# A change to a kernel

A Trainium2 kernel in raw Bass. Each change is traced through the code before it is run; then its result is given, and at the end why.

## The inputs

From the reference program:

~~~python
kernel_name = 'mk_decoder_postln_d1_seqx_r8_d62d4e'
~~~

The reference program's inputs, by name, type and shape:

~~~text
x: float32 [64, 128, 128]
ctx_768: float32 [64, 77, 96]
L0_attn_attention_mask: float32 [4, 128]
L0_attn_rel_embeddings: float32 [64, 128]
L0_attn_Wq: float32 [128, 128]
L0_attn_bq: float32 [128]
L0_attn_Wk: float32 [128, 128]
L0_attn_bk: float32 [128]
L0_attn_Wv: float32 [128, 128]
L0_attn_bv: float32 [128]
L0_attn_Wo: float32 [128, 128]
L0_attn_bo: float32 [128]
L0_attn_ln_scale: float32 [128]
L0_attn_ln_bias: float32 [128]
L0_xattn_W_d2v: float32 [128, 96]
L0_xattn_b_d2v: float32 [128]
L0_xattn_W_img: float32 [128, 128]
L0_xattn_b_img: float32 [128]
L0_xattn_W_txt: float32 [128, 128]
L0_xattn_b_txt: float32 [128]
L0_xattn_W_att0: float32 [64, 128]
L0_xattn_b_att0: float32 [64]
L0_xattn_W_att1: float32 [64, 128]
L0_xattn_b_att1: float32 [64]
L0_xattn_W_f1: float32 [512, 256]
L0_xattn_b_f1: float32 [512]
L0_xattn_W_f2: float32 [128, 512]
L0_xattn_b_f2: float32 [128]
L0_ffn_Wg: float32 [4, 128, 4]
L0_ffn_bg: float32 [4, 4]
L0_ffn_W1: float32 [4, 128, 512]
L0_ffn_b1: float32 [4, 512]
L0_ffn_W2: float32 [4, 512, 128]
L0_ffn_b2: float32 [4, 128]
~~~

## The kernel

This version passes the check below. Parts that the changes do not touch are left out, as marked.

~~~python
import math
from contextlib import ExitStack
import numpy as np
import concourse.bass as bass
from concourse import mybir
F32 = mybir.dt.float32
F16 = mybir.dt.float16
BF16 = mybir.dt.bfloat16
ALU = mybir.AluOpType
ACT = mybir.ActivationFunctionType
AX_X = mybir.AxisListType.X
AX_XY = mybir.AxisListType.XY
RMAX = bass.bass_isa.ReduceOp.max
P = 128
B, S, H = 64, 128, 128
NB = 4
NBLK = B // NB
TOK = NB * S
NH = 16
DH = H // NH
SPAN = 32
MAX_REL = 64
ATT_SCALE = -1.0 / math.sqrt(3.0 * DH)
HG = 4
UNITS = NB * NH // HG
UPB = NH // HG
NG = NH // HG
K3 = 3 * HG * DH
WIN = 2 * S - 1
ROWX = 2 * NG * 2 * NB
RPC = TOK // ROWX
CHUNKS = S // RPC
TILES = 4 * NG
TAIL = CHUNKS // 2
C2P_MID, P2C_MID = 47, 17
CONSTS, TAB, BUILT = 21, 10, 4
DVE_CHUNKS = tuple((c, 1) for c in range(CHUNKS) if c % 4 != 3)
ACT_CHUNKS = tuple((c, f) for c in range(CHUNKS) for f in range(2) if (c, f) not in DVE_CHUNKS)
HALVES = ((0, 0), (0, 1), (1, 0))
def by_act(c):
    return sum(1 for k, f in ACT_CHUNKS if k <= c)
def by_dve(c):
    return sum(1 for k, f in DVE_CHUNKS if k <= c)
def row_x(kind, g, j, b):
    return ((kind * NG + g) * 2 + j) * NB + b
class Count:
    def __init__(self, sem, per, credit=0):
        self.sem, self.per, self.credit = sem, per, credit
    def at(self, i, n):
        return i * self.per + (n + self.credit)
def position_buckets():
    mid = SPAN // 2
    r = np.arange(-(S - 1), S)
    def bucket(rel):
        size = np.where(np.abs(rel) < mid, mid - 1, np.abs(rel)).astype(np.float64)
        log = np.ceil(np.round(np.log(size / mid) / math.log((MAX_REL - 1) / mid) * (mid - 1), 5)) + mid
        return np.where(size <= mid, size, log * np.sign(rel)).astype(int)
    c2p = np.clip(bucket(r) + SPAN, 0, 2 * SPAN - 1)
    p2c = np.clip(-bucket(-r) + SPAN, 0, 2 * SPAN - 1)
    return c2p, p2c
def runs(column):
    out, at = [], 0
    while at < len(column):
        end = at
        while end < len(column) and column[end] == column[at]:
            end += 1
        out.append((at, end - at, int(column[at])))
        at = end
    return out
def hold(eng, spare, sem, value):
    eng.wait_ge(sem, value)
    eng.sem_inc(spare, 1)
def identity(pool, tile, n, done, first):
    pool.memset(tile, 0.0).then_inc(done, 1)
    pool.wait_ge(done, first + 1)
    pool.affine_select(out=tile, in_=tile, compare_op=ALU.not_equal, fill=1.0, base=0,
                       pattern=[[-1, n]], channel_multiplier=1).then_inc(done, 1)
def bin_of(bucket):
    if bucket >= 3 * SPAN // 2:
        return bucket - SPAN
    return bucket if bucket < SPAN // 2 else None
def attention_stage(nc, held, dr, X):
    with ExitStack() as ctx:
        def sb(name, shape, dt=F32):
            return ctx.enter_context(nc.sbuf_tensor("a_" + name, shape, dt))
        def bank(name, dt=F32):
            return ctx.enter_context(nc.psum_tensor("a_" + name, [P, 512], dt))
        def sem(name):
            return held.enter_context(nc.semaphore("a_" + name))
        Wq, Wk, Wv, Wo = (sb(n, [P, H]) for n in ("Wq", "Wk", "Wv", "Wo"))
        bq, bk = sb("bq", [P, 1]), sb("bk", [P, 1])
        bkS = sb("bkS", [K3, NG])
        bv_all, bo_all, scale_all, bias_all = (sb(n, [P, H]) for n in ("bv_all", "bo_all", "scale_all", "bias_all"))
        ident = sb("ident", [P, P])
        half = sb("half", [P, NB])
        window = sb("window", [P, WIN], F16)
        table = sb("table", [P, NG, 2, 2, P], F16)
        low_rows = sb("low_rows", [P, 1])
        group_mask = sb("group_mask", [P, HG])
        XB = sb("XB", [P, NB, H])
        xT = sb("xT", [P, S, NB])
        QH, QL, KH, KL = (sb(n, [P, TOK], F16) for n in ("QH", "QL", "KH", "KL"))
        QN, KN = (sb(n, [P, NG, S, NB], F16) for n in ("QN", "KN"))
        QS = sb("QS", [P, NG, NB, S], F16)
        KD = sb("KD", [P, NG, HG, NB, S], F16)
        HM = sb("HM", [P, 2, TOK], F16)
        AB = sb("AB", [P, S, 2, NG, 2, NB], F16)
        POS = sb("POS", [P, 2, ROWX, S])
        VN = sb("VN", [P, NB, NH, DH])
        V = sb("V", [P, NB, NH, DH + 1])
        T = sb("T", [P, 3, HG, S])
        nm = sb("nm", [P, 3, HG])
        E = sb("E", [P, 3, HG, S])
        ET = sb("ET", [P, 3, HG, S])
        rs = sb("rs", [P, 2, NH])
        On = sb("On", [P, 2, H])
        OT = sb("OT", [P, 2, S])
        XO, XL, R = (sb(n, [P, NB, H]) for n in ("XO", "XL", "R"))
        st = sb("st", [P, NB, 6])
        mv = sb("mv", [P, NB, 2])
        rstd = sb("rstd", [P, NB])
        flat = POS[:, :, :, :].rearrange("p f x r -> p (f x r)")
        rel, relT, pos = flat[0:2 * SPAN, 0:H], flat[:, 128:192], flat[:, 192:256]
        WkS = flat[:, 256:640].rearrange("p (g n) -> p g n", g=NG)
        PK = flat[0:K3, 640:896].rearrange("p (g n) -> p g n", g=NG)
        D = flat[0:K3, 896:1152].rearrange("p (g k n) -> p g k n", g=NG, k=2)
        c32 = flat[0:K3, 1152:1160].rearrange("p (k g) -> p k g", k=2)
        rows3 = flat[:, 1160:1172].rearrange("p (a g) -> p a g", a=3)
        col4 = flat[:, 1172:1300].rearrange("p (a n) -> p a n", a=4)
        onecol = flat[:, 1300:1332]
        term = flat[:, 1332:1335]
        flat16 = AB[:, :, :, :, :, :].rearrange("p s k g j b -> p (s k g j b)")
        Dh = flat16[0:K3, 0:256].rearrange("p (g k n) -> p g k n", g=NG, k=2)
        DS = flat16[0:K3, 256:512].rearrange("p (g k n) -> p g k n", g=NG, k=2)
        ch = flat16[0:K3, 512:520].rearrange("p (k g) -> p k g", k=2)
        cs = flat16[0:K3, 520:528].rearrange("p (k g) -> p k g", k=2)
        PS = flat16[0:K3, 1024:2048].rearrange("p (k g n) -> p k g n", k=2, g=NG)
        bh = flat16[:, 2048:4096].rearrange("p (n c) -> p n c", n=4)
        bG = [bank("G0"), bank("G1")]
        bS = [bank("S0"), bank("S1")]
        bE = [bank("E0"), bank("E1")]
        bO = bank("O")
        bM = bank("M")
        loaded, consts = sem("loaded"), sem("consts")
        tab_ps, tab, built = sem("tab_ps"), sem("tab"), sem("built")
        xb, xT_ps, xT_ok, v_ps, vn_ok, v_ok, kd_ok = (
            Count(sem(n), 1) for n in ("xb", "xT_ps", "xT_ok", "v_ps", "vn_ok", "v_ok", "kd_ok"))
        qk_ps, hi_ok, lo_ok = (Count(sem(n), 2) for n in ("qk_ps", "hi_ok", "lo_ok"))
        qn_in, kn_in = Count(sem("qn_in"), 16 * 3 * NG), Count(sem("kn_in"), 16 * 3 * NG)
        a_ps, hm_ok = Count(sem("a_ps"), TILES), Count(sem("hm_ok"), TILES)
        ab_ok = Count(sem("ab_ok"), TILES, credit=2)
        g_ps = Count(sem("g_ps"), CHUNKS)
        ga_ok = Count(sem("ga_ok"), len(ACT_CHUNKS))
        gd_ok = Count(sem("gd_ok"), len(DVE_CHUNKS))
        s_ps = Count(sem("s_ps"), UNITS)
        t_ok = Count(sem("t_ok"), UNITS, credit=2)
        e_ok = Count(sem("e_ok"), UNITS, credit=3)
        et_ps = Count(sem("et_ps"), UNITS, credit=3)
        et_ok = Count(sem("et_ok"), UNITS, credit=2)
        pv = Count(sem("pv"), UNITS, credit=3)
        rs_ok = Count(sem("rs_ok"), NB)
        on_ok = Count(sem("on_ok"), NB, credit=1)
        ot_ps = Count(sem("ot_ps"), NB, credit=2)
        ot_ok = Count(sem("ot_ok"), NB)
        w_ps = Count(sem("w_ps"), NB, credit=2)
        x_ok = Count(sem("x_ok"), 2)
        r_ok = Count(sem("r_ok"), 1, credit=1)
        link_s = Count(sem("link"), 7, credit=1)
        var_ok = Count(sem("var_ok"), 2)
        rstd_ok = Count(sem("rstd_ok"), 2)
        spare_pool, spare_dve, spare_sp = sem("spare_pool"), sem("spare_dve"), sem("spare_sp")
        block = ctx.enter_context(nc.Block())
        c2p_col, p2c_col = position_buckets()
        loads = [(dr["rel"], rel), (dr["Wk"], Wk[:, :]), (dr["bk"].rearrange("(p a) -> p a", a=1), bk[:, :])]
        loads += [(dr["bk"].rearrange("(g p) -> p g", g=NG), bkS[32 * a:32 * a + 32, :]) for a in range(3)]
        loads += [(dr["bq"].rearrange("(p a) -> p a", a=1), bq[:, :]), (dr["Wq"], Wq[:, :]), (dr["Wv"], Wv[:, :]),
                  (dr["bv"].rearrange("(a n) -> a n", a=1).to_broadcast([P, H]), bv_all[:, :])]
        late = [(dr["x"].rearrange("b s h -> s b h"), X[:, 0:B, :]), (dr["Wo"], Wo[:, :]),
                (dr["bo"].rearrange("(a n) -> a n", a=1).to_broadcast([P, H]), bo_all[:, :]),
                (dr["ln_scale"].rearrange("(a n) -> a n", a=1).to_broadcast([P, H]), scale_all[:, :]),
                (dr["ln_bias"].rearrange("(a n) -> a n", a=1).to_broadcast([P, H]), bias_all[:, :])]
        EARLY, LOADS = 16 * len(loads), 16 * (len(loads) + len(late))
        @block.sync
        def _(sp):
            def stack_queries(i, nxt):
                if nxt:
                    hold(sp, spare_sp, a_ps.sem, a_ps.at(i, TILES))
                    hold(sp, spare_sp, kd_ok.sem, kd_ok.at(i, 1))
                hold(sp, spare_sp, lo_ok.sem, lo_ok.at(i, 2 * nxt + 1))
                for g in range(NG):
                    for a, src in enumerate((QH, QH, QL)):
                        sp.dma_start(QN[32 * a:32 * a + 32, g, :, :].rearrange("p s b -> p (s b)"),
                                     src[32 * g:32 * g + 32, :]).then_inc(qn_in.sem, 16)
            def stack_keys(i, nxt):
                hold(sp, spare_sp, lo_ok.sem, lo_ok.at(i, 2 * nxt + 2))
                for g in range(NG):
                    for a, src in enumerate((KH, KL, KH)):
                        sp.dma_start(KN[32 * a:32 * a + 32, g, :, :].rearrange("p s b -> p (s b)"),
                                     src[32 * g:32 * g + 32, :]).then_inc(kn_in.sem, 16)
            with nc.allow_non_contiguous_dma(reason="bias columns, once"):
                for src, dst in loads + late:
                    sp.dma_start(dst, src).then_inc(loaded, 16)
            stack_queries(0, 0)
            stack_keys(0, 0)
            with sp.Fori(0, NBLK) as i:
                stack_queries(i, 1)
                stack_keys(i, 1)
        @block.gpsimd
        def _(pool):
            def copy_block(i, nxt):
                if nxt:
                    hold(pool, spare_pool, xT_ps.sem, xT_ps.at(i, 1))
                at = (i + 1) * NB if nxt else 0
                pool.tensor_copy(XB[:, :, :], X[:, bass.ds(at, NB), :]).then_inc(xb.sem, 1)
            def residuals(i):
                hold(pool, spare_pool, link_s.sem, link_s.at(i, 0))
                for vec, dst in ((bo_all, XO), (bias_all, XL)):
                    pool.tensor_tensor(dst[:, :, :], X[:, bass.ds(i * NB, NB), :],
                                       vec[:, :].rearrange("p (a h) -> p a h", a=1).to_broadcast([P, NB, H]),
                                       ALU.add).then_inc(x_ok.sem, 1)
            def spread_keys(i, nxt):
                if nxt:
                    hold(pool, spare_pool, s_ps.sem, s_ps.at(i, UNITS))
                hold(pool, spare_pool, qn_in.sem, qn_in.at(i, qn_in.per * (1 + nxt)))
                hold(pool, spare_pool, kn_in.sem, kn_in.at(i, kn_in.per * (1 + nxt)))
                pool.tensor_copy(QS[:, :, :, :], QN[:, :, :, :].rearrange("p g s b -> p g b s"))
                for h in range(HG):
                    last = pool.tensor_scalar(KD[:, :, h, :, :], KN[:, :, :, :].rearrange("p g s b -> p g b s"),
                                              group_mask[:, h:h + 1], 1.0, ALU.mult, ALU.mult)
                last.then_inc(kd_ok.sem, 1)
            def values_out(i, nxt):
                if nxt:
                    hold(pool, spare_pool, pv.sem, pv.at(i, UNITS))
                hold(pool, spare_pool, vn_ok.sem, vn_ok.at(i, 1 + nxt))
                pool.tensor_copy(V[:, :, :, 0:DH], VN[:, :, :, :]).then_inc(v_ok.sem, 1)
            n = 2
            def const(ins):
                nonlocal n
                n += 1
                ins.then_inc(consts, 1)
                pool.wait_ge(consts, n)
            identity(pool, ident[:, :], P, consts, 0)
            const(pool.memset(rows3, 1.0))
            const(pool.memset(col4, 0.0))
            const(pool.affine_select(out=rows3, in_=rows3, compare_op=ALU.is_ge, fill=0.0, base=0,
                                     pattern=[[-32, 3], [-DH, HG]], channel_multiplier=1))
            const(pool.affine_select(out=rows3, in_=rows3, compare_op=ALU.is_ge, fill=0.0, base=DH - 1,
                                     pattern=[[32, 3], [DH, HG]], channel_multiplier=-1))
# ... lines 249 to 262 left out
            const(pool.memset(V[:, :, :, DH:DH + 1], 1.0))
            const(pool.memset(X[:, B:B + NB, :], 0.0))
            const(pool.memset(half[:, :], -0.5))
            assert n == CONSTS
            pool.wait_ge(loaded, LOADS)
            copy_block(0, 0)
            pool.wait_ge(built, BUILT)
            spread_keys(0, 0)
            values_out(0, 0)
            with pool.Fori(0, NBLK) as i:
                copy_block(i, 1)
                residuals(i)
                spread_keys(i, 1)
                values_out(i, 1)
                for n in range(2):
                    pool.wait_ge(var_ok.sem, var_ok.at(i, n + 1))
                    pool.tensor_tensor(rstd[:, :], rstd[:, :], half[:, :], ALU.pow).then_inc(rstd_ok.sem, 1)
        @block.tensor
        def _(pe):
            def transposes(i, nxt):
                pe.wait_ge(xb.sem, xb.at(i, 1 + nxt))
                if nxt:
                    pe.wait_ge(r_ok.sem, r_ok.at(i, 0))
                for b in range(NB):
                    last = pe.transpose(bM[:, b * S:(b + 1) * S], XB[:, b, :], ident[:, :])
                last.then_inc(xT_ps.sem, 1)
            def project_qk(i, nxt):
                pe.wait_ge(xT_ok.sem, xT_ok.at(i, 1 + nxt))
                pe.matmul(bG[0][:, :], Wq[:, :], xT[:, ::-1, :], start=True, stop=True).then_inc(qk_ps.sem, 1)
                pe.matmul(bG[1][:, :], Wk[:, :], xT[:, :, :], start=True, stop=True).then_inc(qk_ps.sem, 1)
            def project_v(i, nxt):
                for b in range(NB):
                    last = pe.matmul(bM[:, b * S:(b + 1) * S], xT[:, :, b], Wv[:, :], start=True, stop=True)
                last.then_inc(v_ps.sem, 1)
            def bucket_tile(i, nxt, n):
                kind, g, j = n // (2 * NG), n // 2 % NG, n % 2
                if n < 2:
                    pe.wait_ge(lo_ok.sem, lo_ok.at(i, 2 * nxt + n + 1))
                else:
                    pe.wait_ge(ab_ok.sem, ab_ok.at(i, TILES * nxt + n - 1))
                if n == 0:
                    pe.wait_ge(qn_in.sem, qn_in.at(i, qn_in.per * (1 + nxt)))
                if n == 2 * NG:
                    pe.wait_ge(kn_in.sem, kn_in.at(i, kn_in.per * (1 + nxt)))
                pe.matmul(bG[n % 2][:, :], table[:, g, kind, j, :], (QN, KN)[kind][:, g, :, :],
                          start=True, stop=True).then_inc(a_ps.sem, 1)
            def position_chunk(i, nxt, c):
                banks = (bG, bS)[c % 2]
                if c == 0:
                    pe.wait_ge(ab_ok.sem, ab_ok.at(i, TILES * (1 + nxt)))
                if c == 1 and nxt:
                    pe.wait_ge(t_ok.sem, t_ok.at(i, UNITS))
                if c >= 2:
                    pe.wait_ge(ga_ok.sem, ga_ok.at(i, ga_ok.per * nxt + by_act(c - 2)))
                    pe.wait_ge(gd_ok.sem, gd_ok.at(i, gd_ok.per * nxt + by_dve(c - 2)))
                for r in range(RPC):
                    at = c * RPC + r
                    for f in range(2):
                        last = pe.matmul(banks[f][:, r * ROWX:(r + 1) * ROWX], window[64 * f:64 * f + 64, at:at + S],
                                         AB[64 * f:64 * f + 64, at, :, :, :, :], start=True, stop=True)
                last.then_inc(g_ps.sem, 1)
            def scores(i, u):
                b, g = u // UPB, u % UPB
                pe.wait_ge(t_ok.sem, t_ok.at(i, u - 1))
                dst = bS[u % 2]
                pe.matmul(dst[:, :], QS[0:K3, g, b, :], KD[0:K3, g, :, b, :], start=True, stop=False,
                          skip_group_check=True)
                for h in range(HG):
                    last = pe.matmul(dst[:, h * S:(h + 1) * S], POS[:, h // 2, row_x(0, g, h % 2, b), :], ident[:, :],
                                     start=False, stop=h == HG - 1, is_transpose=True, skip_group_check=True)
                last.then_inc(s_ps.sem, 1)
            def exp_transposes(i, w):
                pe.wait_ge(e_ok.sem, e_ok.at(i, w + 1))
                pe.wait_ge(et_ok.sem, et_ok.at(i, w - 1))
                for h in range(HG):
                    last = pe.transpose(bE[w % 2][:, h * S:(h + 1) * S], E[:, w % 3, h, :], ident[:, :])
                last.then_inc(et_ps.sem, 1)
            def weighted_values(i, w):
                b, g = w // UPB, w % UPB
                pe.wait_ge(et_ok.sem, et_ok.at(i, w + 1))
                if g == 0:
                    pe.wait_ge(on_ok.sem, on_ok.at(i, b))
                    if b == 0:
                        pe.wait_ge(v_ok.sem, v_ok.at(i, 1))
                for h in range(HG):
                    at = (g * HG + h) * (DH + 1)
                    last = pe.matmul(bO[:, at:at + DH + 1], ET[:, w % 3, h, :], V[:, b, g * HG + h, :],
                                     start=True, stop=True)
                last.then_inc(pv.sem, 1)
            def out_transpose(i, b):
                pe.wait_ge(on_ok.sem, on_ok.at(i, b + 1))
                if b == 0:
                    pe.wait_ge(vn_ok.sem, vn_ok.at(i, 2))
                pe.transpose(bM[:, b * S:(b + 1) * S], On[:, b % 2, :], ident[:, :]).then_inc(ot_ps.sem, 1)
            def out_project(i, b):
                pe.wait_ge(ot_ok.sem, ot_ok.at(i, b + 1))
                pe.matmul(bM[:, b * H:(b + 1) * H], OT[:, b % 2, :], Wo[:, :], start=True, stop=True)\
                    .then_inc(w_ps.sem, 1)
            pe.wait_ge(consts, CONSTS)
            pe.wait_ge(loaded, LOADS)
            pe.sem_inc(et_ps.sem, et_ps.credit)
            pe.sem_inc(pv.sem, pv.credit)
            pe.sem_inc(ot_ps.sem, ot_ps.credit)
            pe.sem_inc(w_ps.sem, w_ps.credit)
            pe.transpose(bO[:, 0:2 * SPAN], rel, ident[0:2 * SPAN, 0:2 * SPAN]).then_inc(tab_ps, 1)
            transposes(0, 0)
            pe.wait_ge(tab, 2)
            pe.matmul(bO[:, 64:64 + 2 * SPAN], Wk[:, :], relT, start=True, stop=True)
            for g in range(NG):
                last = pe.matmul(bE[0][0:K3, g * 64:(g + 1) * 64], WkS[:, g, :], relT, start=True, stop=True)
            last.then_inc(tab_ps, 1)
            pe.wait_ge(tab, 5)
            project_qk(0, 0)
            project_v(0, 0)
            pe.wait_ge(tab, TAB)
            for n in range(2 * NG):
                kind, g = n // NG, n % NG
                last = pe.matmul((bS + bE)[n // 2][:, n % 2 * 256:n % 2 * 256 + 256], PS[:, kind, g, :],
                                 table[0:K3, g, kind, :, :], start=True, stop=True)
            last.then_inc(tab_ps, 1)
            pe.wait_ge(built, BUILT)
            for n in range(TILES):
                bucket_tile(0, 0, n)
            for c in range(CHUNKS):
                position_chunk(0, 0, c)
            with pe.Fori(0, NBLK) as i:
                pe.wait_ge(ga_ok.sem, ga_ok.at(i, ga_ok.per))
                pe.wait_ge(gd_ok.sem, gd_ok.at(i, gd_ok.per))
                pe.wait_ge(kd_ok.sem, kd_ok.at(i, 1))
                for u in range(UNITS + TAIL):
                    if u < UNITS:
                        scores(i, u)
                    if 0 <= u - 2 < UNITS:
                        exp_transposes(i, u - 2)
                    if 0 <= u - 4 < UNITS:
                        weighted_values(i, u - 4)
                    if u == 0:
                        transposes(i, 1)
                    if u == 1:
                        project_qk(i, 1)
                    if u == 2:
                        project_v(i, 1)
                    for n in range(2 * (u - 6), 2 * (u - 6) + 2):
                        if 0 <= n < TILES:
                            bucket_tile(i, 1, n)
                    if u >= 8 and (u - 8) % UPB == 0:
                        out_transpose(i, (u - 8) // UPB)
                    if u >= 9 and (u - 9) % UPB == 0:
                        out_project(i, (u - 9) // UPB)
                    if u >= UNITS:
                        for c in (2 * (u - UNITS), 2 * (u - UNITS) + 1):
                            position_chunk(i, 1, c)
        def spread_rows(banks, c, f):
            return (POS[:, f, :, c * RPC:(c + 1) * RPC],
                    banks[c % 2][f][:, :].rearrange("p (r x) -> p x r", x=ROWX))
        @block.scalar
        def _(act):
            def x_columns(i, nxt):
                act.wait_ge(xT_ps.sem, xT_ps.at(i, 1 + nxt))
                act.activation(xT[:, :, :].rearrange("p s b -> p b s"), bM[:, :].rearrange("p (b s) -> p b s", b=NB),
                               ACT.Copy).then_inc(xT_ok.sem, 1)
            def high_half(i, nxt, n):
                act.wait_ge(qk_ps.sem, qk_ps.at(i, 2 * nxt + n + 1))
                if nxt:
                    done = (qn_in, kn_in)[n]
                    act.wait_ge(done.sem, done.at(i, done.per))
                act.activation((QH, KH)[n][:, :], bG[n][:, :], ACT.Identity, bias=(bq, bk)[n][:, :])\
# ... lines 430 to 445 left out
            def exponentials(i, u):
                act.wait_ge(t_ok.sem, t_ok.at(i, u + 1))
                act.wait_ge(et_ps.sem, et_ps.at(i, u - 2))
                for h in range(HG):
                    last = act.activation(E[:, u % 3, h, :], T[:, u % 3, h, :], ACT.Exp, bias=nm[:, u % 3, h:h + 1],
                                          scale=-1.0)
                last.then_inc(e_ok.sem, 1)
            def out_columns(i, b):
                act.wait_ge(ot_ps.sem, ot_ps.at(i, b + 1))
                act.wait_ge(w_ps.sem, w_ps.at(i, b - 1))
                act.activation(OT[:, b % 2, ::-1], bM[:, b * S:(b + 1) * S], ACT.Copy).then_inc(ot_ok.sem, 1)
            act.wait_ge(consts, CONSTS)
            act.wait_ge(loaded, LOADS)
            act.sem_inc(e_ok.sem, e_ok.credit)
            act.sem_inc(et_ok.sem, et_ok.credit)
            x_columns(0, 0)
            act.wait_ge(tab, 5)
            for n in range(2):
                high_half(0, 0, n)
            for n in range(TILES):
                high_rows(0, 0, n)
            for c in range(CHUNKS):
                evacuate(0, 0, c)
            with act.Fori(0, NBLK) as i:
                for u in range(UNITS + TAIL):
                    if u == 0:
                        x_columns(i, 1)
                    if u == 1:
                        high_half(i, 1, 0)
                        high_half(i, 1, 1)
                    if 0 <= u - 3 < UNITS:
                        exp_columns(i, u - 3)
                    for n in range(2 * (u - 6), 2 * (u - 6) + 2):
                        if 0 <= n < TILES:
                            high_rows(i, 1, n)
                    if u < UNITS:
                        exponentials(i, u)
                    if u >= 8 and (u - 8) % UPB == 0:
                        out_columns(i, (u - 8) // UPB)
                    if u >= UNITS:
                        if u == UNITS:
                            act.wait_ge(t_ok.sem, t_ok.at(i, UNITS))
                        for c in (2 * (u - UNITS), 2 * (u - UNITS) + 1):
                            evacuate(i, 1, c)
        @block.vector
        def _(dve):
            def low_half(i, nxt, n):
                dve.wait_ge(hi_ok.sem, hi_ok.at(i, 2 * nxt + n + 1))
                if nxt:
                    done = (qn_in, kn_in)[n]
                    dve.wait_ge(done.sem, done.at(i, done.per))
                dve.scalar_tensor_tensor((QL, KL)[n][:, :], bG[n][:, :], (bq, bk)[n][:, :], (QH, KH)[n][:, :],
                                         ALU.add, ALU.subtract).then_inc(lo_ok.sem, 1)
            def values_in(i, nxt):
                dve.wait_ge(v_ps.sem, v_ps.at(i, 1 + nxt))
                if nxt:
                    dve.wait_ge(v_ok.sem, v_ok.at(i, 1))
                dve.tensor_tensor(VN[:, :, :, :].rearrange("p b h d -> p b (h d)"),
                                  bM[:, :].rearrange("p (b n) -> p b n", b=NB),
                                  bv_all[:, :].rearrange("p (a n) -> p a n", a=1).to_broadcast([P, NB, H]),
                                  ALU.add).then_inc(vn_ok.sem, 1)
            def split_rows(i, nxt, n):
                kind, g, j = n // (2 * NG), n // 2 % NG, n % 2
                dve.wait_ge(hm_ok.sem, hm_ok.at(i, TILES * nxt + n + 1))
                if n == 0 and nxt:
                    dve.wait_ge(g_ps.sem, g_ps.at(i, CHUNKS))
                dve.tensor_tensor(AB[:, :, kind, g, j, :], bG[n % 2][:, :].rearrange("p (s b) -> p s b", b=NB),
                                  HM[:, n % 2, :].rearrange("p (s b) -> p s b", b=NB), ALU.subtract)\
                    .then_inc(ab_ok.sem, 1)
            def evacuate(i, nxt, c):
                for f in range(2):
                    if (c, f) in DVE_CHUNKS:
                        dve.wait_ge(g_ps.sem, g_ps.at(i, CHUNKS * nxt + c + 1))
                        dst, src = spread_rows((bG, bS), c, f)
                        dve.tensor_copy(dst, src).then_inc(gd_ok.sem, 1)
            def add_positions(i, u):
                b, g = u // UPB, u % UPB
                hold(dve, spare_dve, s_ps.sem, s_ps.at(i, u + 1))
                hold(dve, spare_dve, e_ok.sem, e_ok.at(i, u - 2))
                for h in range(HG):
                    last = dve.tensor_tensor_reduce(out=T[:, u % 3, h, :], in0=bS[u % 2][:, h * S:(h + 1) * S],
                                                    in1=POS[:, h // 2, row_x(1, g, h % 2, b), :], scale=1.0,
                                                    scalar=3.0e38, op0=ALU.add, op1=ALU.min,
                                                    accum_out=nm[:, u % 3, h:h + 1])
                last.then_inc(t_ok.sem, 1)
            def softmax_outputs(i, b):
                dve.wait_ge(pv.sem, pv.at(i, UPB * (b + 1)))
                o = bO[:, 0:NH * (DH + 1)].rearrange("p (h e) -> p h e", h=NH)
                dve.reciprocal(rs[:, b % 2, :], o[:, :, DH]).then_inc(rs_ok.sem, 1)
                dve.wait_ge(rs_ok.sem, rs_ok.at(i, b + 1))
                dve.wait_ge(ot_ps.sem, ot_ps.at(i, b - 1))
                dve.tensor_tensor(On[:, b % 2, :].rearrange("p (h d) -> p h d", h=NH), o[:, :, 0:DH],
                                  rs[:, b % 2, :].rearrange("p (h a) -> p h a", a=1).to_broadcast([P, NH, DH]),
                                  ALU.mult).then_inc(on_ok.sem, 1)
            def statistics(i, k, n):
                for b in range(NB):
                    last = dve.bn_stats(st[:, b, :], R[:, b, :])
                last.then_inc(link_s.sem, 1)
                hold(dve, spare_dve, link_s.sem, link_s.at(i, n + 1))
                for b in range(NB):
                    last = dve.bn_aggr(mv[:, b, :], st[:, b, :])
                last.then_inc(link_s.sem, 1)
                dve.wait_ge(link_s.sem, link_s.at(i, n + 2))
                dve.tensor_scalar(rstd[:, :], mv[:, :, 1], (1e-7, 1e-5)[k], None, ALU.add).then_inc(var_ok.sem, 1)
            def output_sum(i):
                dve.wait_ge(w_ps.sem, w_ps.at(i, NB))
                hold(dve, spare_dve, x_ok.sem, x_ok.at(i, 2))
                dve.tensor_tensor(R[:, :, :], bM[:, :].rearrange("p (b h) -> p b h", b=NB), XO[:, :, :],
                                  ALU.add).then_inc(r_ok.sem, 1)
                dve.wait_ge(r_ok.sem, r_ok.at(i, 1))
                statistics(i, 0, 0)
            def first_norm(i):
                for b in range(NB):
                    last = dve.scalar_tensor_tensor(R[:, b, :], R[:, b, :], mv[:, b, 0:1], scale_all[:, :],
                                                    ALU.subtract, ALU.mult)
                last.then_inc(link_s.sem, 1)
                dve.wait_ge(link_s.sem, link_s.at(i, 3))
                dve.wait_ge(rstd_ok.sem, rstd_ok.at(i, 1))
                for b in range(NB):
                    last = dve.scalar_tensor_tensor(R[:, b, :], R[:, b, :], rstd[:, b:b + 1], XL[:, b, :],
                                                    ALU.mult, ALU.add)
                last.then_inc(link_s.sem, 1)
                dve.wait_ge(link_s.sem, link_s.at(i, 4))
                statistics(i, 1, 4)
            def second_norm(i):
                dve.wait_ge(rstd_ok.sem, rstd_ok.at(i, 2))
                for b in range(NB):
                    last = dve.tensor_scalar(X[:, bass.ds(i * NB + b, 1), :], R[:, b, :], mv[:, b, 0:1],
                                             rstd[:, b:b + 1], ALU.subtract, ALU.mult)
                last.then_inc(link_s.sem, 1)
                hold(dve, spare_dve, link_s.sem, link_s.at(i, 7))
            n = 0
            def step(*instructions):
                nonlocal n
                n += 1
                instructions[-1].then_inc(tab, 1)
                dve.wait_ge(tab, n)
            dve.sem_inc(t_ok.sem, t_ok.credit)
            dve.sem_inc(ab_ok.sem, ab_ok.credit)
            dve.sem_inc(on_ok.sem, on_ok.credit)
            dve.sem_inc(r_ok.sem, r_ok.credit)
            dve.sem_inc(link_s.sem, link_s.credit)
            dve.wait_ge(consts, CONSTS)
            dve.wait_ge(loaded, LOADS)
            for a in range(3):
                last = dve.tensor_copy(WkS[:, :, 32 * a:32 * a + 32], Wk[:, :].rearrange("p (g n) -> p g n", g=NG))
            step(last)
            dve.wait_ge(tab_ps, 1)
            step(dve.tensor_copy(relT, bO[:, 0:2 * SPAN]))
            dve.wait_ge(tab_ps, 2)
            dve.tensor_scalar(pos, bO[:, 64:64 + 2 * SPAN], bk[:, :], None, ALU.add)
            for g in range(NG):
                last = dve.tensor_scalar(PK[:, g, :], bE[0][0:K3, g * 64:(g + 1) * 64], bkS[:, g:g + 1], None, ALU.add)
            step(last)
            dve.tensor_scalar(bq[:, :], bq[:, :], pos[:, P2C_MID:P2C_MID + 1], ATT_SCALE, ALU.add, ALU.mult)
            step(dve.tensor_tensor(bk[:, :], bk[:, :], pos[:, C2P_MID:C2P_MID + 1], ALU.add))
            step(dve.tensor_scalar(Wq[:, :], Wq[:, :], ATT_SCALE, None, ALU.mult))
            def centre(bucket, width):
                return PK[:, :, bucket:bucket + 1].to_broadcast([K3, NG, width])
            hs = SPAN // 2
            dve.tensor_tensor(D[:, :, 0, 0:hs], PK[:, :, 0:hs], centre(C2P_MID, hs), ALU.subtract)
            dve.tensor_tensor(D[:, :, 0, hs:], PK[:, :, 3 * hs:], centre(C2P_MID, hs), ALU.subtract)
            dve.tensor_tensor(D[:, :, 1, 0:hs + 1], PK[:, :, 0:hs + 1], centre(P2C_MID, hs + 1), ALU.subtract)
            dve.tensor_tensor(D[:, :, 1, hs + 1:], PK[:, :, 3 * hs + 1:], centre(P2C_MID, hs - 1), ALU.subtract)
            dve.tensor_scalar(c32[:, 0, :], PK[:, :, P2C_MID], -ATT_SCALE, None, ALU.mult)
            step(dve.tensor_scalar(c32[:, 1, :], PK[:, :, C2P_MID], -1.0, None, ALU.mult))
            step(dve.tensor_scalar(D[:, :, 1, :], D[:, :, 1, :], ATT_SCALE, None, ALU.mult))
            dve.tensor_copy(Dh, D)
            dve.tensor_copy(ch, c32)
            dve.tensor_reduce(onecol, col4.rearrange("p a n -> p n a"), AX_X, ALU.add)
            step(dve.tensor_reduce(group_mask[:, :], rows3.rearrange("p a g -> p g a"), AX_X, ALU.add))
            for k in range(2):
                dve.scalar_tensor_tensor(DS[:, :, k, :], Dh[:, :, k, :], term[0:K3, k:k + 1], D[:, :, k, :],
                                         ALU.mult, ALU.add)
                last = dve.scalar_tensor_tensor(cs[:, k, :], ch[:, k, :], term[0:K3, 1 - k:2 - k], c32[:, k, :],
                                                ALU.mult, ALU.add)
            step(last)
            for k in range(2):
                dve.tensor_copy(PS[:, k, :, K3:K3 + 2], cs[:, k, :].rearrange("p (g a) -> p g a", a=1)
                                .to_broadcast([K3, NG, 2]))
            for f in range(2):
                for j in range(2):
                    for twice in range(2):
                        at = 64 * f + 32 * twice
                        for k in range(2):
                            last = dve.tensor_scalar(table[0:K3, :, k, j, at:at + 32], DS[:, :, k, :],
                                                     group_mask[0:K3, 2 * f + j:2 * f + j + 1], None, ALU.mult)
            step(last)
            assert n == TAB
            dve.memset(window[:, :], 0.0).then_inc(built, 1)
            dve.wait_ge(built, 1)
            for at, width, bucket in runs(c2p_col[::-1]):
                k = bin_of(bucket)
                if k is not None:
                    last = dve.tensor_copy(window[:, at:at + width], onecol[:, k:k + 1].to_broadcast([P, width]))
            last.then_inc(built, 1)
            dve.wait_ge(tab_ps, 3)
            for m in range(4):
                last = dve.tensor_scalar(bh[K3:P, m, :], (bS + bE)[m][K3:P, :], term[K3:P, 2:3], None, ALU.mult)
            last.then_inc(built, 1)
            dve.wait_ge(built, 3)
            for m in range(4):
                kind, g = m // 2, m % 2 * 2
                last = dve.tensor_tensor(table[K3:P, g:g + 2, kind, :, :].rearrange("p g j n -> p g (j n)"),
                                         (bS + bE)[m][K3:P, :].rearrange("p (g n) -> p g n", g=2),
                                         bh[K3:P, m, :].rearrange("p (g n) -> p g n", g=2), ALU.subtract)
            last.then_inc(built, 1)
            for k in range(2):
                low_half(0, 0, k)
            values_in(0, 0)
            dve.wait_ge(built, BUILT)
            for k in range(TILES):
                split_rows(0, 0, k)
            for c in range(CHUNKS):
                evacuate(0, 0, c)
            with dve.Fori(0, NBLK) as i:
                for u in range(UNITS + TAIL):
                    if u >= 8 and (u - 8) % UPB == 0 and (u - 8) // UPB < NB:
                        softmax_outputs(i, (u - 8) // UPB)
                    if u < UNITS:
                        add_positions(i, u)
                    if u == 1:
                        low_half(i, 1, 0)
                        low_half(i, 1, 1)
                    if u == 2:
                        values_in(i, 1)
                    for k in range(2 * (u - 6), 2 * (u - 6) + 2):
                        if 0 <= k < TILES:
                            split_rows(i, 1, k)
                    if u >= UNITS:
                        for c in (2 * (u - UNITS), 2 * (u - UNITS) + 1):
                            evacuate(i, 1, c)
                    if u == UNITS + TAIL - 2:
                        output_sum(i)
                first_norm(i)
                second_norm(i)
CTX, DIN = 77, 96
CB4 = NB * CTX
PITCH = 80
MAGIC = 12582912.0
FFN = 512
OC = FFN // P
EMB_SCALE = 1.0 / math.sqrt(H)
QUANT = ("d2v", "img", "txt", "att0", "att1", "f1", "f2")
def cross_attention_stage(nc, held, dr, X, CUR):
    used = []
    with ExitStack() as ctx:
        def sb(name, shape, dt=F32):
            return ctx.enter_context(nc.sbuf_tensor("b_" + name, shape, dt))
        def bank(name, dt=F32):
            return ctx.enter_context(nc.psum_tensor("b_" + name, [P, 2048 // mybir.dt.size(dt)], dt))
        def sem(name):
            used.append(ctx.enter_context(nc.semaphore("b_" + name)))
            return used[-1]
        VIS = sb("VIS", [P, B, CTX])
        IMG = sb("IMG", [P, B, CTX])
        KT = [VIS, sb("KT1", [P, B, CTX])]
        shape = {"d2v": (P, 1, DIN), "img": (P, 1, H), "txt": (P, 1, H), "att0": (H // 2, 1, H),
                 "att1": (H // 2, 1, H), "f1": (P, OC, 2 * H), "f2": (P, 1, FFN)}
        def views(tile, dt):
            flat, at, out = tile[:, :, :].rearrange("p b c -> p (b c)"), 0, {}
            if dt != F32:
                flat = flat.bitcast(dt)
            for n in QUANT:
                m, c, k = shape[n]
                out[n] = flat[0:m, at:at + c * k].rearrange("p (c k) -> p c k", c=c)
                at += c * k
            return out
        Wn, Wt, Wb = views(VIS, F32), views(IMG, F32), views(KT[1], BF16)
        QT = {"d2v": sb("QTd2v", [P, 1, P], BF16), "img": sb("QTimg", [P, 1, P], BF16),
              "txt": sb("QTtxt", [P, 1, P], BF16), "att0": sb("QTatt0", [P, 1, P], BF16),
              "att1": sb("QTatt1", [P, 1, P], BF16), "f1": sb("QTf1", [P, 2, FFN], BF16),
              "f2": sb("QTf2", [P, OC, P], BF16)}
        col = {n: sb("c" + n, [P, 1]) for n in ("d2v", "img", "txt", "att0", "att1")}
        bf1 = sb("bf1", [P, OC])
        att_all = sb("att_all", [P, 2, H // 2])
        bf2_all = sb("bf2_all", [P, H])
        wsum = sb("wsum", [P, 7])
        wscale, whalf, wneg = (sb(n, [P, 7]) for n in ("wscale", "whalf", "wneg"))
        ones = sb("ones", [P, P])
        identb = sb("identb", [P, P], BF16)
        ident = sb("ident", [P, P])
        QN = ("ctx", "vis", "img", "x", "cat", "h")
        am, gm, qs, qi = (sb(n, [P, 6]) for n in ("am", "gm", "qs", "qi"))
        sc = sb("sc", [P, 7])
        C = CUR[:, 0:B * DIN].rearrange("p (b d) -> p b d", b=B)
        KV = [sb(f"KV{l}", [P, B, H // 2]) for l in range(2)]
        avg = sb("avg", [P, B])
        qavg = sb("qavg", [P, B], BF16)
        qavg32 = sb("qavg32", [P, B])
        r32 = sb("r32", [P, 4, TOK])
        qb = sb("qb", [P, 4, TOK], BF16)
        qT = sb("qT", [P, 4, TOK], BF16)
        FU = sb("FU", [P, 4, NB, S])
        T = sb("T", [P, 4, NB, CTX])
        A = sb("A", [P, 4, NB, CTX])
        AT = sb("AT", [P, 4, NB, S])
        KB = FU[:, :, :, :].rearrange("p j b (l d) -> p j l b d", l=2)
        mx, sm, ri = (sb(n, [P, 4, NB]) for n in ("mx", "sm", "ri"))
        HM, hm = sb("HM", [P, 2 * OC]), sb("hm", [P, 2 * OC])
        QF = IMG[:, :, :].rearrange("p b d -> p (b d)").bitcast(BF16)[:, 0:B * S].rearrange("p (b s) -> p b s", b=B)
        HR = KT[0][:, :, :].rearrange("p b d -> p (b d)")[:, 0:2 * OC * TOK].rearrange("p (j c t) -> p j c t", j=2, c=OC)
        QH = KT[1][:, :, :].rearrange("p b d -> p (b d)").bitcast(BF16)[:, 0:2 * OC * TOK]\
            .rearrange("p (j c t) -> p j c t", j=2, c=OC)
        R = AT[:, 0:2, :, :]
# ... lines 751 to 1270 left out
        def bank(name, dt=F32):
            return ctx.enter_context(nc.psum_tensor("c_" + name, [P, 2048 // mybir.dt.size(dt)], dt))
        def sem(name):
            return held.enter_context(nc.semaphore("c_" + name))
# ... lines 1275 to 1347 left out
        def pairs(name, credit=0):
            return Count(sem(name), 2, credit)
        def groups(name, credit=0):
            return Count(sem(name), GROUPS, credit)
        def chunks(name, credit=0):
# ... lines 1353 to 1557 left out
def output_stage(nc, held, X, CUR, out):
    with ExitStack() as ctx:
        def sb(name, shape, dt=F32):
            return ctx.enter_context(nc.sbuf_tensor("d_" + name, shape, dt))
        def sem(name):
            return held.enter_context(nc.semaphore("d_" + name))
# ... lines 1564 to 1566 left out
        R = sb("R", [P, 2, NB, H])
        O = sb("O", [P, 2, NB, H])
# ... lines 1569 to 1673 left out
~~~

## The check

Each version is built for the chip and then run in the instruction-level simulator with its race detector on. The run must end, and the outputs must be finite and agree with the reference within bounds. A version can fail by a data race, a semaphore race, a deadlock, NaN or inf, wrong values, a read of memory that it has not written, or a refusal by the build. The simulator fills memory that was never written with NaN and refuses most reads of bytes that still belong to an earlier tile. The race detector takes semaphore waits and drains, with what follows from them, as order. Queue order serves between TensorE's matmuls and transposes, except in the row-tile case below; on another engine it does not order a compute instruction's write after an earlier compute instruction's read, whatever the distance. It also counts as data races, when nothing orders them, two engines on one PSUM bank and 32-partition quadrant, reads included; two matmuls from different row tiles of one tiling mode into one bank and quadrant; and two Pool instructions in which different Q7 cores both read or both write the same 16 partitions, the cores being counted from each operand's start partition. A wait on an engine's compute instruction covers its earlier compute instructions. Most reads of SBUF or PSUM bytes last written under another tensor's name are refused, padding included.

## Change 1, to the kernel above

~~~diff
--- before.py
+++ after.py
@@ -32,6 +32,7 @@
 CHUNKS = S // RPC
 TILES = 4 * NG
 TAIL = CHUNKS // 2
+OCOLS = NH * (DH + 1)
 C2P_MID, P2C_MID = 47, 17
 CONSTS, TAB, BUILT = 21, 10, 4
 DVE_CHUNKS = tuple((c, 1) for c in range(CHUNKS) if c % 4 != 3)
@@ -159,7 +160,7 @@
         et_ok = Count(sem("et_ok"), UNITS, credit=2)
         pv = Count(sem("pv"), UNITS, credit=3)
         rs_ok = Count(sem("rs_ok"), NB)
-        on_ok = Count(sem("on_ok"), NB, credit=1)
+        on_ok = Count(sem("on_ok"), NB, credit=2)
         ot_ps = Count(sem("ot_ps"), NB, credit=2)
         ot_ok = Count(sem("ot_ok"), NB)
         w_ps = Count(sem("w_ps"), NB, credit=2)
@@ -341,11 +342,11 @@
                 b, g = w // UPB, w % UPB
                 pe.wait_ge(et_ok.sem, et_ok.at(i, w + 1))
                 if g == 0:
-                    pe.wait_ge(on_ok.sem, on_ok.at(i, b))
+                    pe.wait_ge(on_ok.sem, on_ok.at(i, b - 1))
                     if b == 0:
                         pe.wait_ge(v_ok.sem, v_ok.at(i, 1))
                 for h in range(HG):
-                    at = (g * HG + h) * (DH + 1)
+                    at = b % 2 * OCOLS + (g * HG + h) * (DH + 1)
                     last = pe.matmul(bO[:, at:at + DH + 1], ET[:, w % 3, h, :], V[:, b, g * HG + h, :],
                                      start=True, stop=True)
                 last.then_inc(pv.sem, 1)
@@ -530,7 +531,7 @@
                 last.then_inc(t_ok.sem, 1)
             def softmax_outputs(i, b):
                 dve.wait_ge(pv.sem, pv.at(i, UPB * (b + 1)))
-                o = bO[:, 0:NH * (DH + 1)].rearrange("p (h e) -> p h e", h=NH)
+                o = bO[:, b % 2 * OCOLS:(b % 2 + 1) * OCOLS].rearrange("p (h e) -> p h e", h=NH)
                 dve.reciprocal(rs[:, b % 2, :], o[:, :, DH]).then_inc(rs_ok.sem, 1)
                 dve.wait_ge(rs_ok.sem, rs_ok.at(i, b + 1))
                 dve.wait_ge(ot_ps.sem, ot_ps.at(i, b - 1))
~~~

### Trace

1. The hunks, in order.
- `OCOLS = NH * (DH + 1)`: a new constant, 16 × 9 = 144.
- `on_ok` credit goes from 1 to 2. It touches the initial `dve.sem_inc(on_ok.sem, on_ok.credit)` and every `on_ok.at`.
- `weighted_values`: the wait becomes `on_ok.at(i, b - 1)`, and the matmul columns in bank `bO` shift by `b % 2 * OCOLS`.
- `softmax_outputs`: the view `o` of `bO` shifts by the same amount.

2. Bounds and shapes. `bO` is `[P, 512]` fp32, one 2 KiB bank. For odd b the last matmul has at = 144 + 15 × 9 = 279 and ends at column 288, inside 512. The view `o` is columns 0:144 for even b and 144:288 for odd b, 16 heads × 9. The operands keep their engines, dtypes and memories.

3. Who writes the bytes read? Batch 1 writes columns 144:288 in units w = 4..7, each covering 36 columns. `softmax_outputs` reads them after `pv.at(i, UPB * (b + 1))`. That `pv` increment sits on the last matmul of unit 4b + 3, so all 144 columns of the half are written under the name `bO` before the read.

4. Written-bits. Every matmul in `weighted_values` has `start=True, stop=True`. The Trainium skill, "PSUM — Partial Sum Buffer", states that such a start clears the bits over the bank but leaves the data. Nothing accumulates in `bO` here, so the other half keeps its values.

5. Does the credit break the other user of `on_ok`? The semaphore holds 2 plus the number of finished `On` writes. `out_transpose` waits for `on_ok.at(i, b + 1)` = 4i + b + 3, which needs 4i + b + 1 writes, meaning batch b of block i. For i = 0, b = 0 the value is 3, one write. For i = 15, b = 3 it is 66, all 64 writes. The initial increment is taken from `on_ok.credit`, so both sides move together and the read of `On` stays covered.

6. The relaxed wait by hand. `on_ok.at(i, b - 1)` = 4i + b + 1 needs 4i + b − 1 writes, so only global batch n − 2 must be done, with n = 4i + b.
- i = 0, b = 0: value 1, met by the credit.
- i = 0, b = 1: value 2, also met by the credit alone.
- i = 0, b = 2: value 3, batch 0 done, which frees columns 0:144.
- i = 7, b = 0: value 29, 27 writes, batch 26 done, an even half.
- i = 15, b = 3: value 64, batch 61 done, an odd half.

By address, the reuse of each half is ordered. The wait is weaker than before, and VectorE still waits only on `pv` counts that TensorE has already issued, so no cycle arises.

7. Is the bank as a whole still guarded? On TensorE, `weighted_values(i, u - 4)` for batch 1, w = 4, is issued at u = 8 and writes `bO[:, 144:180]` on all 128 partitions. On VectorE, `softmax_outputs(i, 0)` runs at u = 8 and reads `bO[:, 0:144]` in `dve.reciprocal(rs[:, b % 2, :], o[:, :, DH])` and the following `tensor_tensor`, also on all 128 partitions. Both use the same bank and all four quadrants. The PSUM page of the Trainium skill states that two engines on one bank and quadrant collide even at disjoint columns, and the check counts this as a data race.

8. Does another wait order the pair? The latest TensorE waits up to w = 4 at u = 8 are these.
- `scores(i, 8)` waits for `t_ok.at(i, 7)` = 9 with credit 2, which is `add_positions` for u = 6. VectorE issues that before `softmax_outputs(i, 0)`.
- `exp_transposes(i, 6)` waits for `e_ok.at(i, 7)`, exponentials of unit 6. Those wait for `t_ok.at(i, 7)`, again u = 6.
- `bucket_tile` at u = 7, n = 3, waits for `ab_ok` up to tile 1, from `split_rows` at u = 6.
- The `et_ok` wait follows `exp_columns`, whose lines are left out. In ScalarE's order, `exp_columns` for unit 4 stands at u = 7, after exponentials of unit 6.
- `out_transpose(i, 0)` does wait for batch 0's `On` write, but it is issued after `weighted_values` at u = 8.

In the other direction, VectorE's wait on `pv.at(i, 4)` covers units 0..3 only. The old wait `on_ok.at(i, b)` was the line that placed w = 4 after the reads of batch 0, and the new value is met by the credit. The matmuls of w = 4 and the VectorE reads are therefore unordered.

9. Remaining places. The same gap returns at u = 12 and u = 16, for batches 2 and 3. The setup writes to `bO` at columns 0:128 are unchanged and precede the loop.

10. Weighing. Bounds, written bytes, counts and progress hold. The one fault is the TensorE write into `bO[:, 144:180]` against the VectorE reads of `bO[:, 0:144]` in block 0 at u = 8. No wait orders them on any schedule, so the detector should report a PSUM bank conflict, a data race, before any value check.

Verdict before the run: it fails with a data race (chance of passing: 3 in 100).

### Result

The version failed with a data race.

~~~text
PsumBankConflict: PSUM bank conflict (core 0): DVE READ(a_O) and the earlier PE WRITE(a_O) both use PSUM bank 6, partitions 0-31, and nothing orders them: the earlier instruction is PE instruction #403 and engine DVE is only synchronized with PE instructions through #390.
Prior Instruction I-848 :  PE Matmult out=[dt.float32@a_O_set+171:[[512, 128], [1, 9]]] in=[dt.float32@a_V_set+171:[[576, 128], [1, 9]], dt.float32@a_ET_set+896:[[1536, 128], [1, 128]]] start_tensor_calc=True stop_tensor_calc=True tile_size=(128, 128) tile_position=(0, 0)  update:S[a_pv]++1
Current Instruction I-2181 : DVE Reciprocal wait:S[a_pv]>=R[DVE_tmp_2141] out=[dt.float32@a_rs_set:[[32, 128], [1, 16]]] in=[dt.float32@a_O_set+8:[[512, 128], [9, 16]]]  update:S[a_rs_ok]++1
~~~

## Why change 1 failed

Another version passed the same check. Against the failing version:

~~~diff
--- before.py
+++ after.py
@@ -32,7 +32,6 @@
 CHUNKS = S // RPC
 TILES = 4 * NG
 TAIL = CHUNKS // 2
-OCOLS = NH * (DH + 1)
 C2P_MID, P2C_MID = 47, 17
 CONSTS, TAB, BUILT = 21, 10, 4
 DVE_CHUNKS = tuple((c, 1) for c in range(CHUNKS) if c % 4 != 3)
@@ -160,7 +159,7 @@
         et_ok = Count(sem("et_ok"), UNITS, credit=2)
         pv = Count(sem("pv"), UNITS, credit=3)
         rs_ok = Count(sem("rs_ok"), NB)
-        on_ok = Count(sem("on_ok"), NB, credit=2)
+        on_ok = Count(sem("on_ok"), NB, credit=1)
         ot_ps = Count(sem("ot_ps"), NB, credit=2)
         ot_ok = Count(sem("ot_ok"), NB)
         w_ps = Count(sem("w_ps"), NB, credit=2)
@@ -342,11 +341,11 @@
                 b, g = w // UPB, w % UPB
                 pe.wait_ge(et_ok.sem, et_ok.at(i, w + 1))
                 if g == 0:
-                    pe.wait_ge(on_ok.sem, on_ok.at(i, b - 1))
+                    pe.wait_ge(on_ok.sem, on_ok.at(i, b))
                     if b == 0:
                         pe.wait_ge(v_ok.sem, v_ok.at(i, 1))
                 for h in range(HG):
-                    at = b % 2 * OCOLS + (g * HG + h) * (DH + 1)
+                    at = (g * HG + h) * (DH + 1)
                     last = pe.matmul(bO[:, at:at + DH + 1], ET[:, w % 3, h, :], V[:, b, g * HG + h, :],
                                      start=True, stop=True)
                 last.then_inc(pv.sem, 1)
@@ -531,7 +530,7 @@
                 last.then_inc(t_ok.sem, 1)
             def softmax_outputs(i, b):
                 dve.wait_ge(pv.sem, pv.at(i, UPB * (b + 1)))
-                o = bO[:, b % 2 * OCOLS:(b % 2 + 1) * OCOLS].rearrange("p (h e) -> p h e", h=NH)
+                o = bO[:, 0:NH * (DH + 1)].rearrange("p (h e) -> p h e", h=NH)
                 dve.reciprocal(rs[:, b % 2, :], o[:, :, DH]).then_inc(rs_ok.sem, 1)
                 dve.wait_ge(rs_ok.sem, rs_ok.at(i, b + 1))
                 dve.wait_ge(ot_ps.sem, ot_ps.at(i, b - 1))
@@ -661,10 +660,10 @@
                 evacuate(0, 0, c)
             with dve.Fori(0, NBLK) as i:
                 for u in range(UNITS + TAIL):
-                    if u >= 8 and (u - 8) % UPB == 0 and (u - 8) // UPB < NB:
-                        softmax_outputs(i, (u - 8) // UPB)
                     if u < UNITS:
                         add_positions(i, u)
+                    if u >= 7 and (u - 7) % UPB == 0 and (u - 7) // UPB < NB:
+                        softmax_outputs(i, (u - 7) // UPB)
                     if u == 1:
                         low_half(i, 1, 0)
                         low_half(i, 1, 1)
~~~

The message pairs the matmul `out=a_O_set+171` with the reciprocal `in=a_O_set+8`. Column 171 is 144 + 3 × 9, which is b = 1, g = 0, h = 3, the last matmul of unit w = 4; `a_ET_set+896` = 512 + 3 × 128 agrees. The reciprocal reads the even half, `o[:, :, DH]` in `softmax_outputs`. It is batch 0 of block 0: counted through the printed code, TensorE instruction #403 is the last matmul of w = 4 in block 0, and batch 2's wait `pv.at(i, 12)` would have covered that unit.

The columns differ, but both lie in bank `bO` on the same partitions. The wait `on_ok.at(i, b - 1)` has value 2 for i = 0, b = 1, and the credit of 2 meets it. VectorE's wait `pv.at(i, UPB * (b + 1))` covers units 0 to 3 only. Neither side waits for the other.

The rule comes from the Trainium skill, "PSUM — Partial Sum Buffer": two engines on one bank and quadrant collide even at disjoint columns. The message agrees with it. A chip would be harmed when the two overlap in time: status 1004, and the reads mostly return wrong data.

The passing version restores `pe.wait_ge(on_ok.sem, on_ok.at(i, b))`, which needs 4i + b finished `On` writes. The last of these is the preceding batch's final read of `bO` and follows its reciprocal through `rs_ok`. This wait also protected the original kernel, and it cures the fault. The column offsets are removed on both sides with it. The diff also moves `softmax_outputs` to u = 7, after `add_positions`; that move alone would not order the pair, because TensorE's waits before w = 4 at u = 8 reach only `add_positions` of unit 6 and `split_rows` at u = 6.

The trace in hindsight. Step 7 raised the bank-level question, and step 8 decided it by showing that the credit alone meets the new wait for w = 4. The message names the pair that step 10 forecast: column 171 lies inside `bO[:, 144:180]`, and the read is the reciprocal on the even half. Step 8 rested in part on left-out lines, the body of `exp_columns`. The result settles that doubt, since nothing there ordered the pair. The repeats at u = 12 and u = 16 in step 9 follow from the code but no message reports them; the restored wait closes them too.

To carry over. When a change double-buffers inside one PSUM bank by column offset and relaxes a wait, check whether TensorE can write one half while VectorE reads the other. The wait has to guard the bank and quadrant, not the address range.
